# A change to a kernel

A Trainium2 kernel in raw Bass. Each change is traced through the code before it is run; then its result is given, and at the end why.

## The inputs

The reference program's inputs, by name, type and shape:

~~~text
x: float32 [256, 512]
src: int32 [8192]
dst: int32 [8192]
edge_attr_512: float32 [8192, 512]
node_vec1: float32 [256, 1]
L0_gnn_gcn_W: float32 [7, 512, 512]
L0_gnn_gcn_b: float32 [7, 512]
L0_gnn_norm_g: float32 [7, 512]
L0_gnn_norm_b: float32 [7, 512]
L0_gnn_vn_emb: float32 [512]
L0_gnn_vn_W1: float32 [6, 512, 512]
L0_gnn_vn_b1: float32 [6, 512]
L0_gnn_vn_g: float32 [6, 512]
L0_gnn_vn_beta: float32 [6, 512]
L0_gnn_vn_W2: float32 [6, 512, 512]
L0_gnn_vn_b2: float32 [6, 512]
L1_gnn_f_w1: float32 [64, 16]
L1_gnn_f_b1: float32 [16]
L1_gnn_f_w2: float32 [16, 16]
L1_gnn_f_b2: float32 [16]
L1_gnn_s1_w: float32 [4, 16, 512]
L1_gnn_s1_b: float32 [4, 512]
L1_gnn_b1_w: float32 [4, 16, 512]
L1_gnn_b1_b: float32 [4, 512]
L1_gnn_wq: float32 [4, 512, 512]
L1_gnn_bq: float32 [4, 512]
L1_gnn_wk: float32 [4, 512, 512]
L1_gnn_bk: float32 [4, 512]
L1_gnn_wv: float32 [4, 512, 512]
L1_gnn_bv: float32 [4, 512]
L1_gnn_wo: float32 [4, 512, 512]
L1_gnn_bo: float32 [4, 512]
L1_gnn_s2_w: float32 [4, 16, 512]
L1_gnn_s2_b: float32 [4, 512]
L1_gnn_b2_w: float32 [4, 16, 512]
L1_gnn_b2_b: float32 [4, 512]
L1_gnn_m_w1: float32 [4, 512, 512]
L1_gnn_m_b1: float32 [4, 512]
L1_gnn_m_w2: float32 [4, 512, 512]
L1_gnn_m_b2: float32 [4, 512]
L2_gnn_wc: float32 [512, 512]
L2_gnn_wn: float32 [512, 512]
L2_gnn_bias: float32 [512]
L3_gnn_path_coeffs: float32 [64]
L3_gnn_path_indices: int32 [64, 3]
~~~

## The kernel

This version passes the check below. Parts that the changes do not touch are left out, as marked.

~~~python
from contextlib import ExitStack
import concourse.bass as bass
import concourse.mybir as mybir
import numpy as np
F32 = mybir.dt.float32
BF16 = mybir.dt.bfloat16
I32 = mybir.dt.int32
ALU = mybir.AluOpType
ACT = mybir.ActivationFunctionType
AX = mybir.AxisListType
P = 128
N = 256
NT = N // P
D = 512
CT = D // P
E = 8192
ET = E // P
LAYERS = 7
BLOCKS = 4
HEADS = 4
DH = D // HEADS
NF = 32
NC = 16
SEGS, EXT, PATHS = 16, 32, 64
SIZES = [10, 14, 14, 14, 12]
GROUPS = len(SIZES)
TG = max(SIZES)
START = [sum(SIZES[:g]) for g in range(GROUPS + 1)]
assert START[GROUPS] == ET
RING = 4
BLOCK_ROWS = 8
SETS = PATHS // BLOCK_ROWS
ORDER = [[0, 1, 2, 3, 4, 5, 6, 7], [1, 2, 0, 3, 4, 5, 6, 7], [2, 0, 3, 1, 4, 5, 6, 7], [2, 0, 3, 1, 4, 5, 6, 7],
         [4, 0, 5, 1, 6, 2, 7, 3]]
SETS_OF = [8, 7, 6, 6, 4]
SUMMED_OF = [PATHS - 4 * n for n in SETS_OF]
SPLIT_ROWS, SPLIT_TILE = 12, SIZES[-1] // 2
assert SETS_OF[0] == SETS
SET_AT = [sum(SETS_OF[:g]) for g in range(GROUPS + 1)]
STEP_AT = [2 * sum(SUMMED_OF[:g]) for g in range(GROUPS)] + [2 * sum(SUMMED_OF) + 2 * SPLIT_ROWS]
PIECE = 2
EDGE_AT = [0, 3, 0, 3, 0]
SOURCE_AT = [1, 4, 2, 1, 4]
SUM_AT = [2, 1, 4, 2, 1]
SUMS_AT = 3
ZERO_CUT = 7
HOT = 8
LINKS = 28
FILL_L1_IN, FILL_L3 = (11, 3), 8
TURNED = 8
BY_PE = 6
BY_ACT = 3
HALFWAY = 5
INDEG = 5
FILL_FIRST = 6
FILL_ROW = 3
LN_EPS = 1e-5
MSG_EPS = 1e-7
AHEAD = 2
OUT_ORDER = [0, 2, 3, 1, 4, 5, 6, 7]
CONSTS = 24
MASKED = -1e30
TINY = 1e-30
DEN_SCALE = float(2.0 ** 40)
DEN_SHIFT = float(40 * np.log(2.0))
DEN_TINY = float(2.0 ** -60)
TWO_PI = 2 * np.pi
PI_A = 6.28125
PI_B = float(np.floor((TWO_PI - PI_A) * 2 ** 24) / 2 ** 24)
PI_C = float(TWO_PI - PI_A - PI_B)
ROUND = 12582912.0
PI_CLIP = 3.1415925
COL_A = [("norm_g", LAYERS), ("norm_b", LAYERS), ("vn_emb", 1), ("vn_g", LAYERS - 1), ("vn_beta", LAYERS - 1)]
COL_B = [("vn_b1", LAYERS - 1), ("vn_b2", LAYERS - 1), ("bq", BLOCKS), ("bk", BLOCKS), ("m_b1", BLOCKS)]
def column_table():
    at, col = {}, 0
    for name, n in COL_A + COL_B:
        at[name] = col
        col += CT * n
    return at, CT * sum(n for _, n in COL_A), CT * sum(n for _, n in COL_B)
# ... lines 81 to 83 left out
VN_OUT = 2
VN_SECOND = 4
class Steps:
    def __init__(self, eng, sem):
        self.eng, self.sem, self.base, self.n = eng, sem, 0, 0
    def link(self, ins):
        self.mark(ins)
        self.await_marked()
    def mark(self, ins):
        self.n += 1
        ins.then_inc(self.sem, 1)
    def await_marked(self):
        self.eng.wait_ge(self.sem, self.base + self.n)
    def enter(self, it, per):
        self.outer, self.start, self.per = self.base, self.base + self.n, per
        self.base, self.n = it * per + self.start, 0
    def leave(self, times):
        assert self.n == self.per, self.n
        self.base, self.n = self.start, self.per * times
def gnn_stack_kernel(nc, A, out):
    COL, NCOL_A, NCOL_B = column_table()
    ctx = ExitStack()
    with ctx:
        def sb(name, shape, dt=F32):
            return ctx.enter_context(nc.sbuf_tensor(name, shape, dt))
        def sem(name):
            return ctx.enter_context(nc.semaphore(name))
        PS = ctx.enter_context(nc.psum_tensor("PS", [P, 8, 512], F32))
        def chunks(bank):
            return PS[:, bank:bank + 2, :].rearrange("p b (c n) -> p (b c) n", n=N)
        GW = TG * D
# ... lines 115 to 117 left out
        W = big[:, GW:GW + 6 * CT * D]
        wbuf = [W[:, i * CT * D:(i + 1) * CT * D].rearrange("p (c n) -> p c n", c=CT) for i in range(6)]
        R = big[:, 3 * GW:3 * GW + 10 * 1024]
        spare = big[:, 3 * GW + 10 * 1024:5 * GW]
        def region(k, n=1):
            return R[:, 1024 * k:1024 * (k + n)]
        def as_c(ap):
            return ap.rearrange("p (c n) -> p c n", c=CT)
        def as_t(ap):
            return ap.rearrange("p (t n) -> p t n", t=NT)
# ... lines 128 to 155 left out
        def hotd(j):
            return hotd_xn[:, j, :] if j < 4 else hotd_more[:, j - 4, :]
# ... lines 158 to 169 left out
        cnt = sb("cnt", [P, NT, N])
        cntT = sb("cntT", [P, NT, N])
        mask = sb("mask", [P, NT, N])
        outdeg = sb("outdeg", [P, NT])
        outrec = sb("outrec", [P, NT])
# ... lines 175 to 181 left out
        zero, ln_tiny, den_shift, one, ln_eps = (consts[:, i:i + 1] for i in range(5))
# ... lines 183 to 206 left out
        emb = region(7)[:, 0:P]
# ... lines 208 to 211 left out
        fw1 = sb("fw1", [P, NC])
        fw2 = sb("fw2", [NC, NC])
        fb = sb("fb", [NC, 2])
        cz = region(7)[0:NC, 2 * N:3 * N]
        ce = region(7)[0:NC, 3 * N:4 * N]
# ... lines 217 to 219 left out
        def strip(g):
            return slice(32 * g, 32 * g + NC + 2)
# ... lines 222 to 227 left out
        noise_in, path_in = map(sem, ["noise_in", "path_in"])
# ... lines 229 to 240 left out
        angle_set, emb_set, cond_a, cond_z, cond_e, cond_s, cond_b, cond_set = map(
            sem, ["angle_set", "emb_set", "cond_a", "cond_z", "cond_e", "cond_s", "cond_b", "cond_set"])
# ... lines 243 to 248 left out
        indeg_done, md_ready, mdT_done, ex_ready, mex_ready, den_done, num_done, rec_est, z_ready, conv_done = map(
            sem, ["indeg_done", "md_ready", "mdT_done", "ex_ready", "mex_ready", "den_done", "num_done",
                  "rec_est", "z_ready", "conv_done"])
# ... lines 252 to 265 left out
        h_rows = nc.dram_tensor("h_rows", (N, D), F32, kind="Internal").ap()
        block = ctx.enter_context(nc.Block())
        def halves(bank):
            return PS[:, bank, :].rearrange("p (t d) -> p t d", t=NT)
        def turned_tile(bank):
            return PS[:, bank, :].rearrange("p (c n) -> p c n", c=CT)
        def row_bank(odd):
            return 6 + odd
        def set_bank(k):
            return PS[:, k, 0:N] if k >= 2 else PS[:, k + 2, N:2 * N]
        def bias_of(i):
            k = min(i, 3)
            return brow[:, k * D:(k + 1) * D]
        def rows(ap):
            return ap.rearrange("(c p) n -> p c n", p=P)
        def one_row(ap):
            return ap.rearrange("(a n) -> a n", a=1)
        def nodes(ap):
            return ap.rearrange("(t p) d -> p t d", p=P)
        @block.sync
        def _(sp):
            def load_w(i, weight, bias):
                sp.dma_start(wbuf[i], rows(weight)).then_inc(w_in[i], 16)
                if bias is not None:
                    sp.dma_start(bias_of(i), spread(one_row(bias))).then_inc(w_in[i], 16)
            def spread(row):
                return row.to_broadcast([P, D])
            def load_tab(i, b):
                ws, bs, wb, bb = [("s1_w", "s1_b", "b1_w", "b1_b"), ("s2_w", "s2_b", "b2_w", "b2_b")][i]
                for g in range(4):
                    weight, bias = ((ws, bs), (wb, bb))[g // 2]
                    sp.dma_start(tabw[32 * g:32 * g + NC, i, :], A["L1_gnn_" + weight][b, :, :]).then_inc(tabw_in[i], 16)
                    sp.dma_start(tabw[32 * g + NC:32 * g + NC + 1, i, :],
                                 A["L1_gnn_" + bias][bass.ds(b, 1), :]).then_inc(tabw_in[i], 16)
            sp.dma_start(src_i[:], A["src"].rearrange("(p t) -> p t", t=ET)).then_inc(edges_in, 16)
            sp.dma_start(dst_i[:], A["dst"].rearrange("(p t) -> p t", t=ET)).then_inc(edges_in, 16)
            for t in range(NT):
                both = slice(t * 2 * NF, (t + 1) * 2 * NF)
                sp.dma_start(emb[both, :], A["node_vec1"].rearrange("n a -> a n")[:, t * P:(t + 1) * P].to_broadcast([2 * NF, P])
                             ).then_inc(noise_in, 16)
                sp.dma_start(fw1[both, :], A["L1_gnn_f_w1"]).then_inc(noise_in, 16)
            sp.dma_start(fw2[:], A["L1_gnn_f_w2"]).then_inc(noise_in, 16)
            sp.dma_start(fb[:, 0:1], A["L1_gnn_f_b1"].rearrange("(n a) -> n a", a=1)).then_inc(noise_in, 16)
            sp.dma_start(fb[:, 1:2], A["L1_gnn_f_b2"].rearrange("(n a) -> n a", a=1)).then_inc(noise_in, 16)
            sp.dma_start(x[:], nodes(A["x"])).then_inc(x_in, 16)
            for tile, names in ((par_a, COL_A), (par_b, COL_B)):
# ... lines 312 to 329 left out
            def edge_group(g):
                rows_of = A["edge_attr_512"].rearrange("(p t) d -> p t d", t=ET)
                for at in range(0, SIZES[g], PIECE):
                    if g and at:
                        sp.wait_ge(x2_in[g], 16 * (at // PIECE))
                    sp.dma_start(part[EDGE_AT[g]][:, at:at + PIECE, :], rows_of[:, START[g] + at:START[g] + at + PIECE, :]
                                 ).then_inc(x2_in[g], 16)
            edge_group(0)
            def conv_weights(l):
                sp.wait_ge(conv_done, l * 2)
                sp.wait_ge(bias_added, l)
                sp.dma_start(wbuf[0], rows(A["L0_gnn_gcn_W"][bass.ds(l, 1)].rearrange("a k n -> (a k) n"))).then_inc(w_in[0], 16)
                sp.dma_start(bias_of(0), spread(A["L0_gnn_gcn_b"][bass.ds(l, 1), :])).then_inc(w_in[0], 16)
# ... lines 343 to 359 left out
            def w_at(name, b):
                return rows(A["L1_gnn_" + name][bass.ds(b, 1)].rearrange("a k n -> (a k) n"))
# ... lines 362 to 405 left out
        def _(pool):
# ... lines 407 to 415 left out
            pool.iota(iota_f[:], pattern=[[1, N]], base=0, channel_multiplier=0,
                      allow_small_or_imprecise_dtypes=True).then_inc(consts_set, 1)
            pool.iota(iota_b[:], pattern=[[1, N]], base=0, channel_multiplier=0,
                      allow_small_or_imprecise_dtypes=True).then_inc(consts_set, 1)
            pool.iota(iota_p[:], pattern=[[P, NT]], base=0, channel_multiplier=1,
                      allow_small_or_imprecise_dtypes=True).then_inc(consts_set, 1)
            for k in range(4):
                rows_k = slice(NF * k, NF * (k + 1))
# ... lines 424 to 433 left out
            pool.wait_ge(consts_set, CONSTS)
            pool.wait_ge(noise_in, 16 * 7)
            link(pool.tensor_scalar(freq[:, 0:1], freq_i[:], float(np.float32(TWO_PI / 16)), None, ALU.mult))
            link(pool.tensor_scalar(emb, emb, freq[:, 0:1], None, ALU.mult))
# ... lines 438 to 444 left out
            def inverse_root(n):
                for t in range(NT):
                    pool.wait_ge(ln_var, n * 2 + (t + 1))
                    pool.tensor_tensor(rstd[:, t:t + 1], var[:, t:t + 1], minus_half[:, t:t + 1], ALU.pow).then_inc(ln_est, 1)
# ... lines 449 to 468 left out
            def zero_sums(g):
                pool.memset(part[SUM_AT[g]][:, ZERO_CUT:SIZES[g], :], 0.0).then_inc(acc_zero, 1)
            def fetch_sources(g):
                for j in range(BY_PE if g == 0 else 0, SIZES[g]):
                    tile = START[g] + j
                    pool.indirect_dma_start(out=part[SOURCE_AT[g]][:, j, :], out_offset=None, in_=h_rows,
                                            in_offset=bass.IndirectOffsetOnAxis(ap=src_i[:, tile:tile + 1], axis=0)
                                            ).then_inc(x1_in[g], 16)
# ... lines 477 to 492 left out
        def _(act):
            steps = Steps(act, act_step)
            def turned(tr):
                for b in range(2):
                    act.wait_ge(tr_done, tr * 2 + (b + 1))
                    yield b
            def hot_turn(i, first):
                for k in range(HOT - BY_ACT, HOT):
                    if not first:
                        act.wait_ge(hot_used, i * HOT + (k + 1 - HOT))
                    act.activation(hot_s[:, k, :], iota_f[:], ACT.Square,
                                   bias=src_n[:, bass.ds(i * HOT + k, 1)]).then_inc(src_squared, 1)
                for k in range(HOT - BY_ACT, HOT):
                    n = k + 1 - (HOT - BY_ACT)
                    act.wait_ge(src_squared, i * BY_ACT + n)
                    act.activation(hot_s[:, k, :], hot_s[:, k, :], ACT.Relu, bias=one, scale=-1.0).then_inc(src_hot, 1)
            act.preload_act_table_set("natural_log_exp_and_others")
            act.wait_ge(consts_set, CONSTS)
            act.wait_ge(edges_f, 5)
            hot_turn(0, True)
            with act.Fori(1, ET // HOT) as i:
                hot_turn(i, False)
            act.wait_ge(angle_set, 1)
            act.activation(emb, turns, ACT.Sin, bias=zero).then_inc(emb_set, 1)
            act.preload_act_table_set("natural_log_exp_and_others")
            def layer0(l, odd, first):
                for b in turned(l):
                    for c in (2 * b, 2 * b + 1):
                        if first:
                            act.activation(hT[:, c, :], chunks(0)[:, c, :], ACT.Relu, bias=zero).then_inc(hT_ready, 1)
                        else:
                            act.activation(hT[:, c, :], chunks(0)[:, c, :], ACT.Relu,
                                           bias=cols[:, bass.ds(l * CT + (COL["norm_b"] - CT + c), 1)],
                                           scale=cols[:, bass.ds(l * CT + (COL["norm_g"] - CT + c), 1)],
                                           accum_out=hsum[:, c:c + 1]).then_inc(hT_ready, 1)
                if first:
                    act.wait_ge(cond_z, 1)
                    act.activation(ce, cz, ACT.Exp, bias=zero[0:NC, :], scale=-1.0).then_inc(cond_e, 1)
                for b in range(2):
                    act.wait_ge(mdT_done, l * 2 + (b + 1))
                    act.activation(ex[:, :, b * N:(b + 1) * N], halves(row_bank(odd)), ACT.Exp, bias=zero).then_inc(ex_ready, 1)
                    if b == 0:
                        for c in range(CT):
                            act.wait_ge(vn_set, l * 2 + (c // 2 + 1))
                            act.wait_ge(hT_ready, l * CT + CT)
                            ins = act.activation(hv[:, c, :], hT[:, c, :], ACT.Identity, bias=vn[:, c:c + 1])
                            if c % 2:
                                ins.then_inc(hv_set, 1)
                for b in range(2):
                    act.wait_ge(den_done, l * 2 + (b + 1))
                    steps.link(act.activation(rec[:, 2 * b:2 * b + 2, :], chunks(0)[:, 2 * b:2 * b + 2, :], ACT.Ln,
                                              bias=ln_tiny, scale=DEN_SCALE))
                    act.activation(rec[:, 2 * b:2 * b + 2, :], rec[:, 2 * b:2 * b + 2, :], ACT.Exp, bias=den_shift,
                                   scale=-1.0).then_inc(rec_est, 1)
            act.wait_ge(cols_set, 2)
            layer0(0, 0, True)
            act.wait_ge(cond_b, 1)
            for g in range(4):
                act.activation(condT[32 * g:32 * g + NC, :], PS[0:NC, row_bank(0), 0:N], ACT.Identity, bias=fb[:, 1:2]).then_inc(cond_set, 1)
            with act.Fori(0, (LAYERS - 1) // 2) as i:
                steps.enter(i, 4)
                layer0(i * 2 + 1, 1, False)
                layer0(i * 2 + 2, 0, False)
            steps.leave((LAYERS - 1) // 2)
            def y_turned(k, bank):
                for t in range(NT):
                    act.wait_ge(yT_done, k * 2 + (t + 1))
                    for some in (slice(0, 2), slice(2, CT)):
                        act.activation(hT[:, some, t * P:(t + 1) * P], turned_tile(bank + t)[:, some, :],
                                       ACT.Copy).then_inc(yT_ready, 1)
            def block1(b, last):
                y_turned(b * 2, 2)
                for hd in range(HEADS):
                    act.wait_ge(q_done, b * 2 + (hd // 2 + 1))
                    act.activation(qT[:, hd, :], chunks(0)[:, hd, :], ACT.Identity,
                                   bias=cols[:, bass.ds(b * CT + (COL["bq"] + hd), 1)]).then_inc(q_ready, 1)
                for t in range(NT):
                    act.wait_ge(smax_ready, b * 2 + (t + 1))
                    for hd in range(HEADS):
                        k = t * HEADS + hd
                        act.activation(prob[:, t, hd, :], prob[:, t, hd, :], ACT.Exp,
                                       bias=nmax[:, k:k + 1]).then_inc(exp_ready, 1)
                act.wait_ge(rden_set, b * 2 + 1)
                for hd in range(HEADS):
                    act.activation(prob[:, 0, hd, :], prob[:, 0, hd, :], ACT.Copy, scale=rden[:, hd:hd + 1]).then_inc(p_act, 1)
                act.wait_ge(v_done, b * 2 + 2)
                act.activation(v[:, 1, :], PS[:, 1, :], ACT.Copy).then_inc(v_act, 1)
# ... lines 580 to 587 left out
                for c in range(CT):
                    act.wait_ge(up_done, b * 2 + 1)
                    act.activation(mT[:, c, 0:P], turned_tile(2)[:, c, :], ACT.Relu,
                                   bias=cols[:, bass.ds(b * CT + (COL["m_b1"] + c), 1)]).then_inc(up_act, 1)
            with act.Fori(0, BLOCKS - 1) as b:
                block1(b, False)
            block1(BLOCKS - 1, True)
            for t in range(NT):
                act.wait_ge(tr_done, TR_L2 * 2 + (t + 1))
                for some in (slice(0, 2), slice(2, CT)):
                    act.activation(hT[:, some, t * P:(t + 1) * P], turned_tile(t)[:, some, :], ACT.Relu,
                                   bias=zero).then_inc(yT_ready, 1)
            for t in range(NT):
                act.wait_ge(beta_done, t + 1)
                act.activation(v[:, t, :], PS[:, 2 + t, :], ACT.Copy).then_inc(beta_ready, 1)
            def hot(g, j):
                tile = START[g] + j
                act.activation(hotd(j), iota_f[:], ACT.Square, bias=dst_n[:, tile:tile + 1]).then_inc(hot_squared, 1)
                act.wait_ge(hot_squared, tile + 1)
                act.activation(hotd(j), hotd(j), ACT.Relu, bias=one, scale=-1.0).then_inc(hotd_ready, 1)
            def zero_sums(g):
                cut = part[SUM_AT[g]][:, 0:ZERO_CUT, :].rearrange("p j d -> p (j d)")
                act.activation(cut, zero.to_broadcast([P, ZERO_CUT * D]), ACT.Copy).then_inc(acc_zero, 1)
            act.wait_ge(h_ready, NT)
            zero_sums(0)
# ... lines 613 to 621 left out
            for k in OUT_ORDER:
                act.wait_ge(set_used, SET_AT[GROUPS - 1] + max(0, k - (SETS - SETS_OF[-1]) + 1))
                act.activation(set_sums[:, k, :], set_bank(k), ACT.Copy, scale=setcoef[:, k:k + 1]).then_inc(sums_out, 1)
        @block.tensor
        def _(pe):
            def mm(o, lhsT, rhs, start, stop):
                return pe.matmul(o, lhsT, rhs, start=start, stop=stop)
            def count(i):
                for k in range(HOT):
                    pe.wait_ge(hot_ready, i * (2 * HOT - BY_ACT) + (k + 1 + min(k + 1, HOT - BY_ACT)))
                    if k >= HOT - BY_ACT:
                        pe.wait_ge(src_hot, i * BY_ACT + (k + 1 - (HOT - BY_ACT)))
                    for s in range(NT):
                        ins = pe.matmul(PS[:, 2 + s, 0:N], hot_s[:, k, s * P:(s + 1) * P], hot_d[:, k, :],
                                        start=False, stop=True, skip_group_check=True)
                    ins.then_inc(hot_used, 1)
            with pe.Fori(0, HALFWAY) as i:
                count(i)
            pe.wait_ge(consts_set, CONSTS)
            pe.wait_ge(par_in, 16 * (len(COL_A) + len(COL_B)))
            pe.transpose(PS[:, 0, 0:NCOL_A], par_a, ident[0:NCOL_A, 0:NCOL_A]).then_inc(par_turned, 1)
            pe.transpose(PS[:, 1, 0:NCOL_B], par_b, ident[0:NCOL_B, 0:NCOL_B]).then_inc(par_turned, 1)
            with pe.Fori(HALFWAY, ET // HOT) as i:
                count(i)
            pe.wait_ge(noise_in, 16 * 7)
            pe.wait_ge(emb_set, 1)
            for t in range(NT):
                both = slice(t * 2 * NF, (t + 1) * 2 * NF)
                if t:
                    pe.wait_ge(cond_a, 1)
                mm(PS[0:NC, 6, t * P:(t + 1) * P], fw1[both, :], emb[both, :], True, True).then_inc(cond_a, 1)
            def turn(tr, ready, value):
                for t in range(NT):
                    pe.wait_ge(ready, value + (t + 1))
                    for c in range(CT):
                        ins = pe.transpose(chunks(0)[:, c, t * P:(t + 1) * P], xn[:, t, c * P:(c + 1) * P], ident[:])
                        if t == NT - 1 and c % 2:
                            ins.then_inc(tr_done, 1)
            def dense(bank, inT, i, done, ready, value):
                for t in range(NT):
                    for c in range(CT):
                        if t == 0 and c % 2 == 0 and ready is not None:
                            pe.wait_ge(ready, value + (c // 2 + 1))
                        ins = mm(PS[:, bank + t, :], inT[:, c, t * P:(t + 1) * P], wbuf[i][:, c, :], c == 0, c == CT - 1)
                    ins.then_inc(done, 1)
            def dense_T(bank, i, inT, done, ready, value):
                for o in range(CT):
                    for c in range(CT):
                        if o == 0 and c % 2 == 0 and ready is not None:
                            pe.wait_ge(ready, value + (c // 2 + 1))
                        ins = mm(chunks(bank)[:, o, :], wbuf[i][:, c, o * P:(o + 1) * P], inT[:, c, :], c == 0, c == CT - 1)
                    if o % 2:
                        ins.then_inc(done, 1)
            def column(col, c):
                return col[:, c:c + 1].to_broadcast([P, P])
            def vn_row_bias(l, odd):
                pe.wait_ge(b1_in, 16)
                mm(PS[:, row_bank(odd), 0:N], ones[0:1, :], b1_rows[:, bass.ds(l * D - D, N)], True, False)
            def vn_row_part(l, odd, lo, hi):
                pe.wait_ge(w_in[1], l * 16)
                pe.wait_ge(vn_set, l * 2 - 1 if hi <= 2 else l * 2)
                for c in range(lo, hi):
                    mm(PS[:, row_bank(odd), 0:N], column(vn, c), wbuf[1][:, c, 0:N], False, False)
            def vn_second_half(l):
                pe.wait_ge(st_set, l * 2 + 1)
                mm(PS[:, VN_SECOND, 0:N], ones[0:1, :], b1_rows[:, bass.ds(l * D - D + N, N)], True, False)
                for c in range(CT):
                    mm(PS[:, VN_SECOND, 0:N], column(vn, c), wbuf[1][:, c, N:2 * N], False, False)
            def keep_busy(bank, n):
                for _ in range(n):
                    mm(PS[:, bank, 0:N], ident[:], iota_f[:], True, True)
            def layer0(l, odd, first, last):
                if not first:
                    vn_row_part(l, odd, 1, CT)
                    vn_second_half(l)
                turn(l, ln_out, l * 2)
                if first:
                    keep_busy(4, FILL_FIRST)
                    pe.wait_ge(cnt_set, NT)
                    for s in range(NT):
                        ins = mm(PS[:, INDEG, 0:N], ones[:], cnt[:, s, :], s == 0, s == NT - 1)
                    ins.then_inc(indeg_done, 1)
                if not first:
                    for c, half in ((0, 0), (0, 1), (1, 0), (1, 1), (2, 0), (3, 0), (2, 1), (3, 1)):
                        if half == 0:
                            pe.wait_ge(hT_ready, l * CT + (c + 1))
                        ins = mm(PS[:, VN_SECOND if half else row_bank(odd), 0:N], column(hsum, c),
                                 wbuf[1][:, c, half * N:(half + 1) * N], False, c == CT - 1)
                        if c == CT - 1:
                            ins.then_inc(vn_hidden, 1)
# ... lines 712 to 722 left out
                def turn_md(b):
                    pe.wait_ge(md_ready, l * 2 + (b + 1))
                    if b:
                        pe.wait_ge(mex_ready, l * 2 + 1)
                    for c in range(2):
                        for t in range(NT):
                            ins = pe.transpose(halves(row_bank(odd))[:, t, c * P:(c + 1) * P],
                                               md[:, 2 * b + c, t * P:(t + 1) * P], ident[:])
                    ins.then_inc(mdT_done, 1)
                def gather(bank, val, ready, done, b):
                    pe.wait_ge(ready, l * 2 + (b + 1))
                    for c in (2 * b, 2 * b + 1):
                        for t in range(NT):
                            ins = mm(chunks(bank)[:, c, :], val[:, t, c * P:(c + 1) * P], cnt[:, t, :], t == 0, t == NT - 1)
                    ins.then_inc(done, 1)
                turn_md(0)
                if not last:
                    vn_row_part(l + 1, 1 - odd, 0, 1)
                gather(0, ex, ex_ready, den_done, 0)
                turn_md(1)
                gather(2, mex, mex_ready, num_done, 0)
                gather(0, ex, ex_ready, den_done, 1)
                gather(2, mex, mex_ready, num_done, 1)
                if first:
                    pe.wait_ge(cond_s, 1)
                    mm(PS[0:NC, row_bank(0), 0:N], fw2[:], cz, True, True).then_inc(cond_b, 1)
                pe.wait_ge(w_in[0], l * 32 + 32)
                for b in range(2):
                    pe.wait_ge(z_ready, l * 2 + (b + 1))
                    for t in range(NT):
                        for c in (2 * b, 2 * b + 1):
                            ins = mm(PS[:, 4 + t, :], z[:, c, t * P:(t + 1) * P], wbuf[0][:, c, :], c == 0, c == CT - 1)
                        if b:
                            ins.then_inc(conv_done, 1)
            pe.wait_ge(cols_set, 2)
            layer0(0, 0, True, False)
            pe.wait_ge(cond_set, 4)
            with pe.Fori(0, (LAYERS - 3) // 2) as i:
                layer0(i * 2 + 1, 1, False, False)
                layer0(i * 2 + 2, 0, False, False)
            layer0(LAYERS - 2, 1, False, False)
            layer0(LAYERS - 1, 0, False, True)
            def tables(i, b):
                pe.wait_ge(tabw_in[i], b * 128 + 128)
                for j in (0, 2, 1, 3):
                    t = j % 2
                    mm(PS[:, 4 + j, :], condT[strip(j), t * P:(t + 1) * P], tabw[strip(j), i, :], True, True).then_inc(tab_done, 1)
            def turn_y(k, bank, t):
                pe.wait_ge(y_ready, k * 2 + (t + 1))
                for c in range(CT):
                    ins = pe.transpose(turned_tile(bank + t)[:, c, :], xn[:, t, c * P:(c + 1) * P], ident[:])
                ins.then_inc(yT_done, 1)
            def up_tile(t, ready):
                for o in range(CT):
                    for c in range(CT):
                        if o == 0 and c % 2 == 0:
                            pe.wait_ge(yT_ready, ready + c // 2)
                        ins = mm(turned_tile(2 + t)[:, o, :], wbuf[1][:, c, o * P:(o + 1) * P],
                                 hT[:, c, t * P:(t + 1) * P], c == 0, c == CT - 1)
                ins.then_inc(up_done, 1)
            def block1(b, last):
# ... lines 784 to 804 left out
                for c in range(CT):
                    mm(PS[:, 1, :], hT[:, c, P:2 * P], wbuf[5][:, c, :], c == 0, False)
                mm(PS[:, 1, :], ones[0:1, :], bias_of(5)[0:1, :], False, True).then_inc(v_done, 1)
                pe.wait_ge(v_ready, b + 1)
                for t in range(NT):
# ... lines 810 to 859 left out
            def turn_tile(t):
                pe.wait_ge(ln_out, OUT_L2 * 2 + (t + 1))
                for c in range(CT):
                    ins = pe.transpose(turned_tile(t)[:, c, :], xn[:, t, c * P:(c + 1) * P], ident[:])
                ins.then_inc(tr_done, 1)
            def dense_tile(bank, i, t, done):
                for c in range(CT):
                    if c % 2 == 0:
                        pe.wait_ge(yT_ready, TURNED * BLOCKS + (2 * t + c // 2 + 1))
                    ins = mm(PS[:, bank + t, :], hT[:, c, t * P:(t + 1) * P], wbuf[i][:, c, :], c == 0, c == CT - 1)
                ins.then_inc(done, 1)
# ... lines 871 to 891 left out
            def add_tile(g, j):
                for t in range(NT):
                    ins = pe.matmul(PS[:, t, :], hotd(j)[:, t * P:(t + 1) * P], part[SUM_AT[g]][:, j, :],
                                    start=g == 0 and j == 0, stop=True, skip_group_check=True)
                ins.then_inc(tile_summed, 1)
            def sum_tiles(g, lo, hi, step):
                pe.wait_ge(path_step, step)
                for j in range(lo, hi):
                    add_tile(g, j)
            def sum_set(g, i):
                n = SET_AT[g] + i
                pe.wait_ge(set_ready, n + 1)
                for j in range(SIZES[g]):
                    pe.wait_ge(hotd_ready, START[g] + j + 1)
                    ins = pe.matmul(set_bank(SETS - SETS_OF[g] + i), prods[n % 2][:, j, :], hotd(j),
                                    start=g == 0 and j == 0 and SETS - SETS_OF[g] + i != 3, stop=True,
                                    skip_group_check=True)
                ins.then_inc(set_used, 1)
            def turn_sums(lo, hi):
                for n in range(lo, hi):
                    pe.wait_ge(sums_out, hi)
                    k = OUT_ORDER[n]
                    for t in range(NT):
                        ins = pe.transpose(set_bank(k)[:, t * P:(t + 1) * P], set_sums[:, k, t * P:(t + 1) * P], ident[:])
                    ins.then_inc(sums_turned, 1)
# ... lines 917 to 933 left out
        def _(dve):
# ... lines 935 to 937 left out
            def carry():
                carried.append(0)
                dve.memset(idle[0:1, len(carried):len(carried) + 1], 0.0)
            def stats(t, inp):
                return dve.bn_stats(st[:, t, :], inp[:, t, :])
            def aggregate(n, t):
                dve.wait_ge(st_set, n * 2 + (t + 1))
                carry()
                link(dve.bn_aggr(mv[:, t, :], st[:, t, :]))
                dve.tensor_scalar(var[:, t:t + 1], mv[:, t, 1:2], LN_EPS, None, ALU.add).then_inc(ln_var, 1)
            def take_stats(inp):
                for t in range(NT):
                    stats(t, inp).then_inc(st_set, 1)
            def layer_norm(n, inp):
                for t in range(NT):
                    aggregate(n, t)
                normalise_tiles(n, inp)
            def normalise_tiles(n, inp):
                for t in range(NT):
                    normalise(n, t, inp)
            def normalise(n, t, inp):
                dve.wait_ge(ln_est, n * 2 + (t + 1))
                dve.tensor_scalar(xn[:, t, :], inp[:, t, :], mv[:, t, 0:1], rstd[:, t:t + 1],
                                  ALU.subtract, ALU.mult).then_inc(ln_out, 1)
            def residual(t, bank, done, value, to):
                dve.wait_ge(done, value + (t + 1))
                link(dve.tensor_tensor(to[:, t, :], PS[:, bank + t, :], to[:, t, :], ALU.add))
                stats(t, to).then_inc(st_set, 1)
            def add_bias(i, to):
                for t in range(NT):
                    ins = dve.tensor_tensor(to[:, t, :], to[:, t, :], bias_of(i), ALU.add)
                ins.then_inc(bias_added, 1)
# ... lines 970 to 977 left out
            def hot(tile, k):
                if k < HOT - BY_ACT:
                    dve.tensor_scalar(hot_s[:, k, :], iota_b[:], src_f[:, bass.ds(tile, 1)], None, ALU.is_equal).then_inc(hot_ready, 1)
                dve.tensor_scalar(hot_d[:, k, :], iota_b[:], dst_f[:, bass.ds(tile, 1)], None, ALU.is_equal).then_inc(hot_ready, 1)
            def hots(lo, hi):
                with dve.Fori(lo, hi) as i:
                    for k in range(HOT):
                        dve.wait_ge(hot_used, i * HOT + (k + 1 - HOT))
                        hot(i * HOT + k, k)
            for k in range(HOT):
# ... lines 988 to 998 left out
            normalise_tiles(0, x)
            dve.wait_ge(hot_used, ET)
            for s in range(NT):
                dve.tensor_copy(cnt[:, s, :], PS[:, 2 + s, 0:N]).then_inc(cnt_set, 1)
            dve.wait_ge(cnt_set, NT)
            dve.wait_ge(path_in, 32)
# ... lines 1005 to 1007 left out
            def set_coefs():
                coef_of = coef[:].rearrange("p (s r) -> p s r", r=BLOCK_ROWS)
                for q in range(4):
                    quarter = slice(EXT * q, EXT * (q + 1))
                    ins = dve.tensor_copy(setcoef[quarter, :], coef_of[quarter, :, q])
                ins.then_inc(setcoef_set, 1)
            def own_columns(bank, into, first, n):
                for k in range(n):
                    c = first + k
                    ins = dve.tensor_tensor_reduce(out=scrap[:, c, :], in0=PS[:, bank, k * P:(k + 1) * P], in1=ident[:],
                                                   scale=1.0, scalar=0.0, op0=ALU.mult, op1=ALU.add, accum_out=into[:, c:c + 1])
                return ins
            dve.wait_ge(cond_a, NT)
            dve.tensor_scalar(cz, PS[0:NC, 6, 0:N], fb[:, 0:1], None, ALU.add).then_inc(cond_z, 1)
            def layer0(l, odd, first):
                if not first:
                    normalise_tiles(l, h)
                dve.wait_ge(hT_ready, l * CT + CT)
                def par(name, at=0, n=CT):
                    return cols[:, bass.ds(l * CT + (COL[name] - CT + at), n)]
                if first:
                    link(dve.tensor_reduce(hmax[:], hT[:], AX.X, ALU.max))
                    dve.tensor_copy(vn[:], cols[:, COL["vn_emb"]:COL["vn_emb"] + CT]).then_inc(vn_set, 2)
                    dve.wait_ge(vn_set, 2)
                else:
                    dve.wait_ge(vn_hidden, l * 2 - 1)
                    dve.bn_stats(vst[:, 0, :], PS[:, row_bank(odd), 0:N])
                    own_columns(row_bank(odd), vcen, 0, 2)
                    dve.wait_ge(vn_hidden, l * 2)
                    link(dve.bn_stats(vst[:, 1, :], PS[:, VN_SECOND, 0:N]))
# ... lines 1038 to 1065 left out
                link(dve.tensor_scalar(mmax[:], floor[:], -1.0, MSG_EPS, ALU.mult, ALU.add))
                def message(b):
                    half = slice(b * N, (b + 1) * N)
                    dve.wait_ge(mdT_done, l * 2 + (b + 1))
                    dve.wait_ge(ex_ready, l * 2 + (b + 1))
                    dve.tensor_tensor(mex[:, :, half], halves(row_bank(odd)), ex[:, :, half], ALU.mult).then_inc(mex_ready, 1)
                def offset(b):
                    dve.wait_ge(hv_set, l * 2 + (b + 1))
                    for c in (2 * b, 2 * b + 1):
                        ins = dve.scalar_tensor_tensor(out=hv[:, c, :], in0=ind, scalar=mmax[:, c:c + 1], in1=hv[:, c, :],
                                                       op0=ALU.mult, op1=ALU.add)
                    link(ins)
                def aggregated(b):
                    two = slice(2 * b, 2 * b + 2)
                    dve.wait_ge(rec_est, l * 2 + (b + 1))
                    link(dve.tensor_tensor(z[:, two, :], chunks(0)[:, two, :], rec[:, two, :], ALU.mult))
                    link(dve.scalar_tensor_tensor(out=z[:, two, :], in0=z[:, two, :], scalar=-2.0,
                                                  in1=rec[:, two, :], op0=ALU.add, op1=ALU.mult))
                    dve.wait_ge(num_done, l * 2 + (b + 1))
                    link(dve.tensor_tensor(z[:, two, :], chunks(2)[:, two, :], z[:, two, :], ALU.mult))
                    dve.tensor_tensor(z[:, two, :], hv[:, two, :], z[:, two, :], ALU.subtract).then_inc(z_ready, 1)
                if first:
                    dve.wait_ge(indeg_done, 1)
                    link(dve.tensor_scalar(ind, PS[:, INDEG, 0:N], 1.0, None, ALU.min))
                    dve.wait_ge(cond_e, 1)
                    dve.wait_ge(cond_z, 1)
                    link(dve.tensor_scalar(ce, ce, 1.0, None, ALU.add))
                    link(dve.reciprocal(ce, ce))
                    dve.tensor_tensor(cz, cz, ce, ALU.mult).then_inc(cond_s, 1)
                message(0)
                offset(0)
                message(1)
                aggregated(0)
                offset(1)
                aggregated(1)
                if first:
                    dve.wait_ge(gb_in, 32)
                    for t in range(NT):
                        ins = dve.tensor_tensor(x[:, t, :], x[:, t, :], gb[:, 1, :], ALU.add)
                    link(ins)
                    link(dve.tensor_scalar(mask[:], cnt[:], 0.0, MASKED, ALU.is_equal, ALU.mult))
                    link(dve.tensor_reduce(outdeg[:], cnt[:], AX.X, ALU.add))
                    link(dve.reciprocal(outrec[:], outdeg[:]))
                    dve.wait_ge(w_in[0], 32)
                    for t in range(NT):
                        dve.wait_ge(conv_done, t + 1)
                        ins = dve.tensor_tensor(h[:, t, :], PS[:, 4 + t, :], bias_of(0), ALU.add)
                    ins.then_inc(bias_added, 1)
                    dve.wait_ge(bias_added, 1)
                    take_stats(h)
                    for t in range(NT):
                        aggregate(1, t)
                else:
                    dve.wait_ge(w_in[0], l * 32 + 32)
                    carry()
# ... lines 1121 to 1148 left out
            def table_norm(k, t, root):
                dve.wait_ge(tab_done, k * 4 + (2 * t + 1))
                link(dve.scalar_tensor_tensor(out=xn[:, t, :], in0=h[:, t, :], scalar=mv[:, t, 0:1],
                                              in1=PS[:, 4 + t, :], op0=ALU.subtract, op1=ALU.mult))
                dve.wait_ge(ln_est, root)
                dve.wait_ge(tab_done, k * 4 + (2 * t + 2))
                dve.scalar_tensor_tensor(out=xn[:, t, :], in0=xn[:, t, :], scalar=rstd[:, t:t + 1],
                                         in1=PS[:, 6 + t, :], op0=ALU.mult, op1=ALU.add).then_inc(y_ready, 1)
            def cond_norm(k, t):
                aggregate(k + LN_BLOCK, t)
                table_norm(k, t, (k + LN_BLOCK) * 2 + (t + 1))
            def block1(b, last):
# ... lines 1161 to 1182 left out
                for t in range(NT):
# ... lines 1184 to 1191 left out
                    link(dve.tensor_scalar(den[:, four], den[:, four], TINY, None, ALU.max))
                    dve.reciprocal(rden[:, four], den[:, four]).then_inc(rden_set, 1)
                    if t:
                        dve.wait_ge(rden_set, b * 2 + 2)
# ... lines 1196 to 1219 left out
                if last:
# ... lines 1221 to 1224 left out
                    for t in range(NT):
                        dve.tensor_scalar(pick[:, t, :], PS[:, 6:8, :].rearrange("p b n -> p (b n)")[:, 0:BY_PE * P],
                                          iota_p[:, t:t + 1], None, ALU.is_equal).then_inc(pick_ready, 1)
                for t in range(NT):
                    residual(t, 0, down_done, b * 2, x if last else h)
# ... lines 1230 to 1266 left out
            def load_block(k):
                into = regs[len(loads) % 2]
                loads.append(k)
                dve.load(into, path[0:1, 3 * BLOCK_ROWS * k:3 * BLOCK_ROWS * (k + 1)])
                return into
            def bounded(r):
                return dve.snap(r, min_val=0, max_val=(SEGS - 1) * EXT)
            def block_behind(g, at):
                return ORDER[g][at + 1] if at + 1 < len(ORDER[g]) else (ORDER[g + 1][0] if g + 1 < GROUPS else None)
# ... lines 1276 to 1290 left out
                def product(row, slot, tiles, i1, i2):
                    dve.scalar_tensor_tensor(
                        out=prod[:, slot, tiles, :], in0=xs[:, tiles, bass.ds(i1, EXT)], scalar=coef[:, row:row + 1],
                        in1=xe[:, tiles, bass.ds(i2, EXT)], op0=ALU.mult, op1=ALU.mult).then_inc(path_step, 1)
                    step[0] += 1
                    product_at[slot] = step[0]
                def add_product(slot, tiles, i3):
                    o = sums[:, tiles, bass.ds(i3, EXT)]
                    dve.tensor_tensor(o, o, prod[:, slot, tiles, :], ALU.add)._wait_ge(
                        path_step, max(product_at[slot], added_at[0])).then_inc(path_step, 1)
                    step[0] += 1
                    added_at[0] = step[0]
                def set_rows(k, rows):
                    at = SET_AT[g] + k - (SETS - SETS_OF[g])
                    if at >= 2:
                        dve.wait_ge(set_used, at - 1)
                    for q, (i1, i2, _) in enumerate(rows[0:4]):
                        ins = dve.tensor_tensor(prods[at % 2][:, 0:n, q * EXT:(q + 1) * EXT],
                                                xs[:, :, bass.ds(i1, EXT)], xe[:, :, bass.ds(i2, EXT)], ALU.mult)
                    ins.then_inc(set_ready, 1)
                waiting, turn = [], [0]
                def summed_row(row, tiles, i1, i2, i3):
                    if len(waiting) == AHEAD:
                        add_product(*waiting.pop(0))
                    slot = turn[0] % RING
                    turn[0] += 1
                    product(row, slot, tiles, i1, i2)
                    waiting.append((slot, tiles, i3))
# ... lines 1319 to 1361 left out
_OUTS = [((N, D), "float32")]
def kernel(**inputs):
# ... lines 1364 to 1369 left out
    for name in inputs:
        a = _np.ascontiguousarray(inputs[name])
        arrays[f"in_{name}_dram"] = a
        args[name] = nc.dram_tensor(f"in_{name}_dram", a.shape, _mybir.dt.from_np(a.dtype), kind="ExternalInput").ap()
    shape, dtype = _OUTS[0]
    out = nc.dram_tensor("out_0_dram", shape, _mybir.dt.from_np(_np.dtype(dtype)), kind="ExternalOutput").ap()
# ... lines 1376 to 1379 left out
~~~

## The check

Each version is built for the chip and then run in the instruction-level simulator with its race detector on. The run must end, and the outputs must be finite and agree with the reference within bounds. A version can fail by a data race, a semaphore race, a deadlock, NaN or inf, wrong values, a read of memory that it has not written, or a refusal by the build. The simulator fills memory that was never written with NaN and refuses most reads of bytes that still belong to an earlier tile.

## Change 1, to the kernel above

~~~diff
--- before.py
+++ after.py
@@ -53,6 +53,7 @@
 HALFWAY = 5
 INDEG = 5
 FILL_FIRST = 6
+SINE_AT = 6
 FILL_ROW = 3
 LN_EPS = 1e-5
 MSG_EPS = 1e-7
@@ -510,11 +511,13 @@
             act.wait_ge(consts_set, CONSTS)
             act.wait_ge(edges_f, 5)
             hot_turn(0, True)
-            with act.Fori(1, ET // HOT) as i:
+            with act.Fori(1, SINE_AT) as i:
                 hot_turn(i, False)
             act.wait_ge(angle_set, 1)
             act.activation(emb, turns, ACT.Sin, bias=zero).then_inc(emb_set, 1)
             act.preload_act_table_set("natural_log_exp_and_others")
+            with act.Fori(SINE_AT, ET // HOT) as i:
+                hot_turn(i, False)
             def layer0(l, odd, first):
                 for b in turned(l):
                     for c in (2 * b, 2 * b + 1):
@@ -525,9 +528,6 @@
                                            bias=cols[:, bass.ds(l * CT + (COL["norm_b"] - CT + c), 1)],
                                            scale=cols[:, bass.ds(l * CT + (COL["norm_g"] - CT + c), 1)],
                                            accum_out=hsum[:, c:c + 1]).then_inc(hT_ready, 1)
-                if first:
-                    act.wait_ge(cond_z, 1)
-                    act.activation(ce, cz, ACT.Exp, bias=zero[0:NC, :], scale=-1.0).then_inc(cond_e, 1)
                 for b in range(2):
                     act.wait_ge(mdT_done, l * 2 + (b + 1))
                     act.activation(ex[:, :, b * N:(b + 1) * N], halves(row_bank(odd)), ACT.Exp, bias=zero).then_inc(ex_ready, 1)
@@ -544,6 +544,9 @@
                                               bias=ln_tiny, scale=DEN_SCALE))
                     act.activation(rec[:, 2 * b:2 * b + 2, :], rec[:, 2 * b:2 * b + 2, :], ACT.Exp, bias=den_shift,
                                    scale=-1.0).then_inc(rec_est, 1)
+                if first:
+                    act.wait_ge(cond_z, 1)
+                    act.activation(ce, cz, ACT.Exp, bias=zero[0:NC, :], scale=-1.0).then_inc(cond_e, 1)
             act.wait_ge(cols_set, 2)
             layer0(0, 0, True)
             act.wait_ge(cond_b, 1)
@@ -643,13 +646,14 @@
             pe.transpose(PS[:, 1, 0:NCOL_B], par_b, ident[0:NCOL_B, 0:NCOL_B]).then_inc(par_turned, 1)
             with pe.Fori(HALFWAY, ET // HOT) as i:
                 count(i)
-            pe.wait_ge(noise_in, 16 * 7)
-            pe.wait_ge(emb_set, 1)
-            for t in range(NT):
-                both = slice(t * 2 * NF, (t + 1) * 2 * NF)
-                if t:
-                    pe.wait_ge(cond_a, 1)
-                mm(PS[0:NC, 6, t * P:(t + 1) * P], fw1[both, :], emb[both, :], True, True).then_inc(cond_a, 1)
+            def embedding():
+                pe.wait_ge(noise_in, 16 * 7)
+                pe.wait_ge(emb_set, 1)
+                for t in range(NT):
+                    both = slice(t * 2 * NF, (t + 1) * 2 * NF)
+                    if t:
+                        pe.wait_ge(cond_a, 1)
+                    mm(PS[0:NC, 4, t * P:(t + 1) * P], fw1[both, :], emb[both, :], True, True).then_inc(cond_a, 1)
             def turn(tr, ready, value):
                 for t in range(NT):
                     pe.wait_ge(ready, value + (t + 1))
@@ -696,7 +700,8 @@
                     vn_second_half(l)
                 turn(l, ln_out, l * 2)
                 if first:
-                    keep_busy(4, FILL_FIRST)
+                    embedding()
+                    keep_busy(INDEG, FILL_FIRST)
                     pe.wait_ge(cnt_set, NT)
                     for s in range(NT):
                         ins = mm(PS[:, INDEG, 0:N], ones[:], cnt[:, s, :], s == 0, s == NT - 1)
@@ -743,9 +748,6 @@
                 gather(2, mex, mex_ready, num_done, 0)
                 gather(0, ex, ex_ready, den_done, 1)
                 gather(2, mex, mex_ready, num_done, 1)
-                if first:
-                    pe.wait_ge(cond_s, 1)
-                    mm(PS[0:NC, row_bank(0), 0:N], fw2[:], cz, True, True).then_inc(cond_b, 1)
                 pe.wait_ge(w_in[0], l * 32 + 32)
                 for b in range(2):
                     pe.wait_ge(z_ready, l * 2 + (b + 1))
@@ -754,6 +756,9 @@
                             ins = mm(PS[:, 4 + t, :], z[:, c, t * P:(t + 1) * P], wbuf[0][:, c, :], c == 0, c == CT - 1)
                         if b:
                             ins.then_inc(conv_done, 1)
+                if first:
+                    pe.wait_ge(cond_s, 1)
+                    mm(PS[0:NC, row_bank(0), 0:N], fw2[:], cz, True, True).then_inc(cond_b, 1)
             pe.wait_ge(cols_set, 2)
             layer0(0, 0, True, False)
             pe.wait_ge(cond_set, 4)
@@ -1017,11 +1022,13 @@
                     ins = dve.tensor_tensor_reduce(out=scrap[:, c, :], in0=PS[:, bank, k * P:(k + 1) * P], in1=ident[:],
                                                    scale=1.0, scalar=0.0, op0=ALU.mult, op1=ALU.add, accum_out=into[:, c:c + 1])
                 return ins
-            dve.wait_ge(cond_a, NT)
-            dve.tensor_scalar(cz, PS[0:NC, 6, 0:N], fb[:, 0:1], None, ALU.add).then_inc(cond_z, 1)
             def layer0(l, odd, first):
                 if not first:
                     normalise_tiles(l, h)
+                if first:
+                    link(dve.tensor_scalar(mask[:], cnt[:], 0.0, MASKED, ALU.is_equal, ALU.mult))
+                    link(dve.tensor_reduce(outdeg[:], cnt[:], AX.X, ALU.add))
+                    link(dve.reciprocal(outrec[:], outdeg[:]))
                 dve.wait_ge(hT_ready, l * CT + CT)
                 def par(name, at=0, n=CT):
                     return cols[:, bass.ds(l * CT + (COL[name] - CT + at), n)]
@@ -1087,25 +1094,25 @@
                 if first:
                     dve.wait_ge(indeg_done, 1)
                     link(dve.tensor_scalar(ind, PS[:, INDEG, 0:N], 1.0, None, ALU.min))
+                message(0)
+                offset(0)
+                if first:
+                    dve.wait_ge(cond_a, NT)
+                    dve.tensor_scalar(cz, PS[0:NC, 4, 0:N], fb[:, 0:1], None, ALU.add).then_inc(cond_z, 1)
+                message(1)
+                aggregated(0)
+                offset(1)
+                aggregated(1)
+                if first:
                     dve.wait_ge(cond_e, 1)
                     dve.wait_ge(cond_z, 1)
                     link(dve.tensor_scalar(ce, ce, 1.0, None, ALU.add))
                     link(dve.reciprocal(ce, ce))
                     dve.tensor_tensor(cz, cz, ce, ALU.mult).then_inc(cond_s, 1)
-                message(0)
-                offset(0)
-                message(1)
-                aggregated(0)
-                offset(1)
-                aggregated(1)
-                if first:
                     dve.wait_ge(gb_in, 32)
                     for t in range(NT):
                         ins = dve.tensor_tensor(x[:, t, :], x[:, t, :], gb[:, 1, :], ALU.add)
                     link(ins)
-                    link(dve.tensor_scalar(mask[:], cnt[:], 0.0, MASKED, ALU.is_equal, ALU.mult))
-                    link(dve.tensor_reduce(outdeg[:], cnt[:], AX.X, ALU.add))
-                    link(dve.reciprocal(outrec[:], outdeg[:]))
                     dve.wait_ge(w_in[0], 32)
                     for t in range(NT):
                         dve.wait_ge(conv_done, t + 1)
~~~

### Trace

1. The hunks, in order.
   - Constant `SINE_AT = 6`.
   - ACT: the hot-turn loop 1..8 is split into 1..6 and 6..8. `angle_set`, the Sin into `emb`, `emb_set` and the preload sit between the two.
   - ACT `layer0`, first: the Exp from `cz` to `ce` (`cond_z`, `cond_e`) moves from before the `ex` activations to after the `rec` ones.
   - PE: the embedding matmuls become `embedding()`, moved from bank 6 to bank 4 and called after `turn`. `keep_busy` moves from bank 4 to bank 5.
   - PE: the `cond_b` matmul (`fw2`, `cz`, bank 6) moves behind the conv matmuls.
   - DVE: the `cz` bias add moves behind `offset(0)` and reads bank 4. `mask`, `outdeg` and `outrec` move to the start of the first layer. The `ce`/`cz` sigmoid finish moves behind `aggregated(1)`.

2. ACT loops. ET is 64 and HOT is 8, so turns run 0..7: turn 0 is straight, 1..5 are in the first loop, 6 and 7 in the second. Waits use absolute i: turn 1, k=5 waits `hot_used` >= 6; turn 6, k=5 waits >= 46; turn 7, k=7 waits >= 56. `src_squared` at turn 6 waits 19, 20, 21, after 18 from six turns. Every turn occurs once and the counts agree.

3. Can the earlier `angle_set` wait close a cycle? PE's `count(6)` needs `src_hot` >= 19, which now sits behind Sin. A producer of `angle_set` that waited for the last hots would deadlock. The printed chain is on Pool: `pool.wait_ge(consts_set, CONSTS)`, `pool.wait_ge(noise_in, 16 * 7)`, then linked work on `emb`. Nothing printed there waits for counting. The lines that finish `turns` and raise `angle_set` are left out; the printed part shows no cycle.

4. Table sets. Sin needs another set; `preload_act_table_set("natural_log_exp_and_others")` follows it, before turns 6 and 7. Those use Square and Relu, cheap functions; the Trainium skill's page "ScalarE: Activation LUTs" lists such fillers as present in every set. Exp and Ln come after with the right set.

5. `embedding()` in bank 4. It writes `PS[0:NC, 4, 0:128]`, then columns 128:256, each with start True. The second start clears bits only, and nothing accumulates there. The operands start at partitions 0 and 64, so these are different row tiles aimed at one bank, which could collide. `if t: pe.wait_ge(cond_a, 1)` holds the second until the first completes. The neighbour before is the transposes into banks 0 and 1; the one after is `keep_busy` in bank 5. Neither shares bank 4.

6. Bank 5. Six `keep_busy` matmuls with start True write it, then the in-degree pair with start at s == 0. DVE reads it only after `indeg_done`. The Trainium skill's page "TensorE: Matmul & The Clock Gate" says matmuls start and end in program order, so `indeg_done` covers the fillers too. It covers the embedding matmuls as well, should `ind` share bytes with `emb`.

7. Could PE write bank 4 while DVE reads it for `cz`? DVE waits `cond_a` >= 2. The next printed PE writer of bank 4 is conv t=0, behind `z_ready` >= 1. DVE raises that in `aggregated(0)`, after the `cz` read on the same FIFO queue. `vn_row_part(1, 1, 0, 1)` writes bank 7, and `turn_md` writes bank 6. A stretch of PE `layer0` is left out here, so a filler in bank 4 cannot be excluded from print; none is visible.

8. Bank 6 at the late `cond_b` matmul. Earlier readers are ACT's two `ex` activations and DVE's two `mex` products. `cond_s` is raised by DVE after `message(1)`, which itself waited `ex_ready` >= 2. All four reads have ended. ACT then reads bank 6 after `cond_b`, and PE waits `cond_set` >= 4 before layer 1, whose row bank is 7. Bank 6 is next touched after that.

9. Handshake order. PE: turn, embedding, indeg, `turn_md(0)`, gathers, conv, `cond_b`. DVE: mask, hT work, ind, `message(0)`, `offset(0)`, `cz`, `message(1)`, the aggregates, then `cond_e`. ACT: hT, `ex`, `hv`, `rec` 0 and 1, `cond_z`, `ce`. DVE's `cond_a` wait needs only PE's embedding, which needs `emb_set`, raised before ACT's turn 6. ACT's `cond_z` is issued by DVE before `aggregated(0)`, so it does not depend on `rec`. DVE's `cond_e` wait needs ACT past `rec` 1, fed by `den_done` 2, which does not need `cond_s`. PE's conv needs `z_ready` 2, issued before the `cond_e` wait. DVE's `conv_done` wait stands after `cond_s`. No cycle.

10. Data through `cz` and `ce`. ACT reads `cz` after `cond_z`; DVE adds 1 to `ce` after `cond_e`, with links between the add, the reciprocal and the product. The overwrite of `cz` is behind ACT's read through `cond_e`. PE reads it after `cond_s`. Each semaphore still reaches 1 by one increment, and `cond_a` reaches 2.

11. Is region 7 shared with a layer buffer whose life now overlaps? `emb` uses columns 0:128, `cz` 512:768, `ce` 768:1024. In the passing code `cz` already lived from before hT until after the last gather, across hT, md, ex, mex, rec and the first z writes. A four-chunk buffer on that region would already have destroyed it. A buffer covering `ce` or `emb` but not `cz` would be new trouble. `ind` is the plausible one for `emb`, ordered by step 6. The allocation lines are partly left out, so this rests on inference for `ce`.

12. Moved `mask`, `outdeg`, `outrec`. Each has its own tensor. They read `cnt`, complete after `dve.wait_ge(cnt_set, NT)`. Links stand between reduce and reciprocal. The link count is the same in total, outside any loop, so no later base shifts. Their new place needs nothing from PE.

13. Removed orderings. PE no longer waits `emb_set` before `turn`; banks 0 and 1 are released by `pe.wait_ge(cols_set, 2)`, and `xn` by `ln_out`. DVE no longer waits `cond_e` before `message(0)`, which has its own `mdT_done` and `ex_ready` waits. DVE's old bank 6 read before `turn_md` is gone, which removes a hazard. Gathers into banks 2 and 3 follow `cnt_set`.

14. Weighing. No certain fault appears. The riskiest new access is DVE's late read of bank 4, closed by `pe.wait_ge(z_ready, l * 2 + (b + 1))` before conv. The remaining doubt is in unprinted lines: the source of `angle_set`, fillers in PE `layer0`, and aliases of region 7. The forecast is a pass.

Verdict before the run: it passes the check (chance of passing: 87 in 100).

### Result

The version passed the check. It also gave the right result on a Trainium2 chip.

## Why change 1 passed

A near version failed with a data race:

~~~text
PsumBankConflict: PSUM bank conflict (core 0): DVE READ(PS) and the earlier PE WRITE(PS) both use PSUM bank 6, partitions 0-31, and nothing orders them: the earlier instruction is PE instruction #162 and engine DVE is only synchronized with PE instructions through #153.
Prior Instruction I-1601 :  PE Matmult out=[dt.float32@PS_set+3456:[[4096, 128], [1, 128]]] in=[dt.float32@ident_set:[[128, 128], [1, 128]], dt.float32@big_set+24448:[[35840, 128], [1, 128]]] start_tensor_calc=True stop_tensor_calc=True is_transpose=True tile_size=(128, 128) tile_position=(0, 0)  update:S[mdT_done]++1
[cut]
~~~

From that version to this one:

~~~diff
--- before.py
+++ after.py
@@ -654,5 +654,5 @@
                     if t:
                         pe.wait_ge(cond_a, 1)
-                    mm(PS[0:NC, 6, t * P:(t + 1) * P], fw1[both, :], emb[both, :], True, True).then_inc(cond_a, 1)
+                    mm(PS[0:NC, 4, t * P:(t + 1) * P], fw1[both, :], emb[both, :], True, True).then_inc(cond_a, 1)
             def turn(tr, ready, value):
                 for t in range(NT):
@@ -702,5 +702,5 @@
                 if first:
                     embedding()
-                    keep_busy(4, FILL_FIRST)
+                    keep_busy(INDEG, FILL_FIRST)
                     pe.wait_ge(cnt_set, NT)
                     for s in range(NT):
@@ -1099,5 +1099,5 @@
                 if first:
                     dve.wait_ge(cond_a, NT)
-                    dve.tensor_scalar(cz, PS[0:NC, row_bank(0), 0:N], fb[:, 0:1], None, ALU.add).then_inc(cond_z, 1)
+                    dve.tensor_scalar(cz, PS[0:NC, 4, 0:N], fb[:, 0:1], None, ALU.add).then_inc(cond_z, 1)
                 message(1)
                 aggregated(0)
~~~

The delicate place is DVE's `cz` add, now issued after `offset(0)`: the embedding sums must survive in PSUM until then. With `PS[0:NC, 4, 0:N]` they do. `pe.wait_ge(cond_a, 1)` separates the two embedding matmuls, `dve.wait_ge(cond_a, NT)` orders the read behind both, and the next printed bank-4 write, the conv, waits `z_ready`, which DVE raises after the read.

The near version read `row_bank(0)`, bank 6. Its message names a transpose at offset 3456 = 6·512 + 384 that raises `mdT_done`. From PE #153, one `vn_row_part` matmul, four gather matmuls and four transposes reach #162, so it is the end of `turn_md(1)`. That block waits `mex_ready`, raised by `message(0)` before the `cz` read. DVE meets `mdT_done` >= 2 only in `message(1)`, after it. Nothing orders the pair. By the code, `turn_md(0)` would also have overwritten the sums already; no run shows that loss.

`keep_busy` had to leave bank 4, since its start=True matmuls would overwrite the sums there. In bank 5 the in-degree pair starts afresh behind it.

The deciding rule, that two engines on one PSUM bank and quadrant need an order, stands in the message and on the Trainium skill's page "PSUM — Partial Sum Buffer". The original kernel read bank 6 before `layer0`, ahead of these transposes.

The trace in hindsight. The forecast was right. Step 7 decided it: `cond_a` before the bank-4 read, `z_ready` before the conv. It put `turn_md` in bank 6 but did not note what that would do to sums kept there.

Step 4 is false in "lists such fillers as present in every set": the page names relu, copy, identity and abs, not Square. The preload precedes turns 6 and 7 anyway. Step 13 is false in "which removes a hazard": the original read came before `layer0` and that kernel passes the race check.

The pass settles for this build the doubts of steps 3, 7 and 11: `angle_set` closes no cycle, no hidden filler spoils bank 4, and no alias of region 7 bites. Those steps rested partly on left-out lines; step 11 was inference.

To carry over. When a read of a PSUM result moves later past other work, list every write to that bank between producer and new read, fillers included, and find the wait that holds each one back.
